# A change to a kernel

A Trainium2 kernel in raw Bass. Each change is traced through the code before it is run; then its result is given, and at the end why.

## The inputs

From the reference program:

~~~python
kernel_name = 'mk_gnn_ffn_d4_gnn_r16_c24d12'
~~~

The reference program's inputs, by name, type and shape:

~~~text
x: float32 [3125, 256]
src: int32 [53125]
dst: int32 [53125]
edge_attr_64: float32 [53125, 64]
edge_weight: float32 [53125]
L0_gnn_W: float32 [256, 256]
L0_gnn_b: float32 [256]
L0_gnn_a_src: float32 [1, 8, 32]
L0_gnn_a_trg: float32 [1, 8, 32]
L0_ffn_Wr: float32 [256, 8]
L0_ffn_br: float32 [8]
L0_ffn_W1: float32 [8, 256, 512]
L0_ffn_b1: float32 [8, 512]
L0_ffn_W2: float32 [8, 512, 256]
L0_ffn_b2: float32 [8, 256]
L0_ffn_gamma: float32 [256]
L0_ffn_beta: float32 [256]
L1_gnn_weight: float32 [256, 256]
L1_ffn_router_w1: float32 [256, 128]
L1_ffn_router_b1: float32 [128]
L1_ffn_router_w2: float32 [128, 6]
L1_ffn_router_b2: float32 [6]
L1_ffn_expert_w1: float32 [6, 256, 256]
L1_ffn_expert_b1: float32 [6, 256]
L1_ffn_expert_w2: float32 [6, 256, 256]
L1_ffn_expert_b2: float32 [6, 256]
L1_ffn_expert_w3: float32 [6, 256, 256]
L1_ffn_expert_b3: float32 [6, 256]
L2_gnn_W1: float32 [256, 256]
L2_gnn_b1: float32 [256]
L2_gnn_W2: float32 [256, 256]
L2_gnn_b2: float32 [256]
L2_gnn_W3: float32 [256, 256]
L2_gnn_b3: float32 [256]
L2_ffn_router_w: float32 [32, 256]
L2_ffn_router_b: float32 [32]
L2_ffn_W1: float32 [32, 256, 64]
L2_ffn_b1: float32 [32, 64]
L2_ffn_W2: float32 [32, 64, 256]
L2_ffn_b2: float32 [32, 256]
L3_gnn_W1: float32 [320, 256]
L3_gnn_b1: float32 [256]
L3_gnn_W2: float32 [256, 256]
L3_gnn_b2: float32 [256]
L3_gnn_Wg: float32 [320, 256]
L3_gnn_bg: float32 [256]
L3_gnn_gamma: float32 [256]
L3_gnn_beta: float32 [256]
L3_ffn_gamma: float32 [256]
L3_ffn_beta: float32 [256]
L3_ffn_Wr: float32 [256, 8]
L3_ffn_br: float32 [8]
L3_ffn_W1: float32 [8, 256, 512]
L3_ffn_b1: float32 [8, 512]
L3_ffn_W2: float32 [8, 512, 256]
L3_ffn_b2: float32 [8, 256]
~~~

## The kernel

This version passes the check below. Parts that the changes do not touch are left out, as marked.

~~~python
from contextlib import ExitStack
import concourse.bass as bass
from concourse import mybir
F32 = mybir.dt.float32
I32 = mybir.dt.int32
ALU = mybir.AluOpType
ACT = mybir.ActivationFunctionType
X = mybir.AxisListType.X
RMAX = bass.bass_isa.ReduceOp.max
P = 128
NT = 25
N = P * NT
# ... lines 13 to 15 left out
NCH = 416
# ... lines 17 to 29 left out
RUN = NCH
# ... lines 31 to 41 left out
        self.sem = sem
        self.base = 0
    def at(self, n):
        return n + self.base
# ... lines 46 to 111 left out
def build_in(nc, io, out, ctx):
    def sb(name, shape, dt=F32, c=ctx):
        return c.enter_context(nc.sbuf_tensor(name, shape, dt))
    def sig(name):
        return Signal(ctx.enter_context(nc.semaphore(name)))
# ... lines 117 to 120 left out
    stage = sb("stage", [128, RING, 512])
    ident = sb("ident", [128, 128])
    iota = sb("iota", [EC, EC])
    ones = sb("ones", [128, 128])
    src_i = sb("src_i", [EC, NCH], I32)
    dloc = sb("dloc", [EC, NCH])
    ew = sb("ew", [EC, NCH])
    base_i = sb("base_i", [1, NCH // ER, ER], I32)
    dinv = sb("dinv", [P, NT])
    stats = sb("stats", [P, NT, 6])
    small = sb("small", [P, 8, NT])
    ps = ctx.enter_context(nc.psum_tensor("ps", [128, 8, 512], F32))
    off_base = sb("off_base", [128, NCH])
    eps1 = sb("eps1", [128, 1])
    eps2 = sb("eps2", [128, 1])
    upper = sb("upper", [P, P])
    ids = sb("ids", [P, 2, NT])
    spare_rows = sb("spare_rows", [P, 2, TSMAX])
    early = ctx.enter_context(ExitStack())
    cell = sb("cell", [128, RUN], I32, early)
    times_seen = sb("times_seen", [128, RUN], F32, early)
    head = sb("head", [128, 1], F32, early)
    g = Signals(sig)
    gath = [sig(f"gathered{j}") for j in range(AL * ER)]
    tgt_in = [sig(f"targets{h}") for h in range(AL)]
    row_in = [sig(f"target_rows{h}") for h in range(AL)]
    store = [sig(f"row_store{j}") for j in range(RING)]
    wload = [sig(f"weights{e}") for e in range(8)]
    counted = sig("counted")
    reads = [0]
    def starts(eng, ns, m):
        reads[0] += 1
        regs = [eng.alloc_register(f"window{reads[0]}_{r}") for r in range(ER)]
        ns.load(regs, base_i[0:1, bass.ds(m, 1), :].rearrange("p a r -> p (a r)"))
        return [ns.snap(r, donate=True, min_val=0, max_val=N - 1) for r in regs]
    def dram(name, shape):
        return nc.dram_tensor(name, shape, F32).ap()
    t_att = dram("t_att", [N, AROW])
    t_tgt = dram("t_tgt", [N + EC, 2 * HEADS])
    t_row = dram("t_row", [N, D])
    t_dst = dram("t_dst", [128, RUN])
    t_cells = dram("t_cells", [N * CW + 128 * RUN, 1])
    t_count = t_cells[0:N * CW, :].rearrange("(s w) a -> s (w a)", w=CW)
    t_diag = t_cells[0:N * (CW + 1), :].rearrange("(i w) a -> i (w a)", w=CW + 1)[:, 0:1]
    t_edge = dram("t_edge", [N, 2 * D])
    t_back = dram("t_back", [2 * N + TSMAX * P, D])
    t_slot = dram("t_slot", [(NT + 31) * P, D])
    merges = [(k, k >> i) for k in (2 << e for e in range(SORT.bit_length() - 1)) for i in range(1, k.bit_length())]
    LATE_SORT = 28
    def sort_step(dve, keys, m):
        k, j = merges[m]
        ways = min(2, SORT // k)
        buffers = lambda q: (keys if q < LATE_SORT else stage)[:, q % 2, :]
        old, new = (buffers(m + h).rearrange("p (b d m a r) -> p b d m a r", d=ways, m=k // (2 * j), a=2, r=j) for h in range(2))
        if m > 0:
            dve.wait_ge(g.sorted.sem, g.sorted.at(sorted_by(m)))
        for d in range(ways):
            lower, upper = old[:, :, d, :, 0, :], old[:, :, d, :, 1, :]
            nc.vector.tensor_tensor(new[:, :, d, :, d, :], lower, upper, ALU.min).then_inc(g.sorted.sem, 1)
            nc.vector.tensor_tensor(new[:, :, d, :, 1 - d, :], lower, upper, ALU.max).then_inc(g.sorted.sem, 1)
    def sorted_by(m):
        return sum(2 * min(2, SORT // k) for k, _ in merges[:m])
    COUNT_STEPS = 9
    def count_cells(dve):
        ch, c0 = g.sorted, sorted_by(len(merges))
        found = stage[:, len(merges) % 2, 0:RUN]
        fresh = stage[:, 1 - len(merges) % 2, 0:RUN]
        trash, again = stage[:, 2, 0:RUN], stage[:, 3, 0:RUN]
        dve.wait_ge(ch.sem, ch.at(c0))
        nc.vector.memset(again[:, 0:1], 0.0).then_inc(ch.sem, 1)
        nc.vector.memset(fresh[:, RUN - 1:RUN], 1.0).then_inc(ch.sem, 1)
        nc.vector.tensor_tensor(again[:, 1:RUN], found[:, 1:RUN], found[:, 0:RUN - 1], ALU.is_equal).then_inc(ch.sem, 1)
        nc.vector.tensor_tensor(fresh[:, 0:RUN - 1], found[:, 1:RUN], found[:, 0:RUN - 1], ALU.not_equal).then_inc(ch.sem, 1)
        dve.wait_ge(ch.sem, ch.at(c0 + 4))
        nc.vector.tensor_tensor_scan(times_seen[:], again, ones[:, 0:1].to_broadcast([128, RUN]), 0.0, ALU.mult, ALU.add).then_inc(ch.sem, 1)
        nc.vector.tensor_tensor(found, found, trash, ALU.subtract).then_inc(ch.sem, 1)
        dve.wait_ge(ch.sem, ch.at(c0 + 6))
        nc.vector.tensor_tensor(found, found, fresh, ALU.mult).then_inc(ch.sem, 1)
        dve.wait_ge(ch.sem, ch.at(c0 + 7))
        nc.vector.tensor_tensor(found, found, trash, ALU.add).then_inc(ch.sem, 1)
# ... lines 201 to 214 stand in the diff
    def count_loops(dve, c0):
        ch = g.chain
        number, near = stage[:, 0, 0:RUN], stage[:, 1, 0:RUN]
        dve.wait_ge(g.sorted.sem, g.sorted.at(sorted_by(len(merges)) + COUNT_STEPS))
        nc.vector.tensor_copy(number, cell[:]).then_inc(ch.sem, 1)
        dve.wait_ge(ch.sem, ch.at(c0 + 1))
        nc.vector.tensor_scalar(near, number, 1.0 / (CW + 1), ROUND, ALU.mult, ALU.add).then_inc(ch.sem, 1)
        dve.wait_ge(ch.sem, ch.at(c0 + 2))
        nc.vector.tensor_scalar(near, near, ROUND, float(CW + 1), ALU.subtract, ALU.mult).then_inc(ch.sem, 1)
        dve.wait_ge(ch.sem, ch.at(c0 + 3))
        nc.vector.tensor_tensor(near, near, number, ALU.is_equal).then_inc(ch.sem, 1)
        dve.wait_ge(ch.sem, ch.at(c0 + 4))
        nc.vector.tensor_tensor(times_seen[:], times_seen[:], near, ALU.add).then_inc(ch.sem, 1)
    def write_loops(sp, first, tiles):
        with nc.allow_non_contiguous_dma(reason="one cell of each row"):
            sp.dma_start(t_diag[bass.ds(P * first, P * tiles), :].rearrange("(t p) a -> p (t a)", p=P), ones[:, 0:tiles]).then_inc(g.diagonal.sem, 16)
    def meanwhile(block, many):
        @block.gpsimd
        def _(pool):
            count_edges(pool, many)
    def normalize(tag, src, gamma=None, beta=None, to_xn=False, to_featT=False, table=None, scale=None, add_to_x=False, count=0):
        with ExitStack() as c:
            gb = sb(tag + "_gb", [P, 2, D], F32, c) if gamma is not None else None
            mean2, diff, m2, var, sd, rstd, mean = (small[:, k, :] for k in range(7))
            PRE = NT + 6
            PER = 2 if gamma is not None else 0
            LOT_STEPS = RING + 3
            with nc.Block() as block:
                if count:
                    meanwhile(block, count)
                @block.sync
                def _(sp):
                    if gamma is not None:
                        sp.dma_start(gb[:, 0, :], gamma.partition_broadcast(P)).then_inc(g.loaded.sem, 16)
                        sp.dma_start(gb[:, 1, :], beta.partition_broadcast(P)).then_inc(g.loaded.sem, 16)
                    if table is not None:
                        def body(i, first):
                            for j in range(RING):
                                sp.wait_ge(g.rows_ready.sem, g.rows_ready.at(RING * i + j + 1))
                                sp.dma_start(table[bass.ds(P * RING * i + P * j, P), :], stage[0:P, j, 0:D]).then_inc(store[j].sem, 16)
                        rounds(sp, NT // RING, body)
                        for j in range(RING):
                            sp.wait_ge(store[j].sem, store[j].at(16 * NT // RING))
                @block.vector
                def _(dve):
                    ch = g.chain
                    def stat(i, first):
                        for j in range(RING):
                            nc.vector.bn_stats(stats[:, bass.ds(RING * i + j, 1), :], src[:, bass.ds(RING * i + j, 1), :]).then_inc(ch.sem, 1)
                    rounds(dve, NT // RING, stat)
                    dve.wait_ge(ch.sem, ch.at(NT))
                    nc.vector.tensor_tensor(mean2, stats[:, :, 1], stats[:, :, 4], ALU.add).then_inc(ch.sem, 1)
                    nc.vector.tensor_tensor(diff, stats[:, :, 1], stats[:, :, 4], ALU.subtract).then_inc(ch.sem, 1)
                    nc.vector.tensor_tensor(m2, stats[:, :, 2], stats[:, :, 5], ALU.add).then_inc(ch.sem, 1)
                    dve.wait_ge(ch.sem, ch.at(NT + 3))
                    nc.vector.tensor_tensor(var, diff, diff, ALU.mult).then_inc(ch.sem, 1)
                    nc.vector.tensor_scalar(mean, mean2, 0.5, None, ALU.mult).then_inc(ch.sem, 1)
                    dve.wait_ge(ch.sem, ch.at(NT + 5))
                    nc.vector.scalar_tensor_tensor(var, var, D / 4.0, m2, ALU.mult, ALU.add).then_inc(g.pool_step.sem, 1)
                    dve.wait_ge(g.pool_step.sem, g.pool_step.at(1))
                    nc.vector.tensor_scalar(var, var, 1.0 / D, EPS, ALU.mult, ALU.add).then_inc(ch.sem, 1)
                    dve.wait_ge(g.act_step.sem, g.act_step.at(1))
                    nc.vector.reciprocal(rstd, sd).then_inc(g.pool_step.sem, 1)
                    dve.wait_ge(g.pool_step.sem, g.pool_step.at(2))
                    if scale is not None:
                        nc.vector.tensor_tensor(rstd, rstd, scale[:], ALU.mult).then_inc(g.pool_step.sem, 1)
                        dve.wait_ge(g.pool_step.sem, g.pool_step.at(3))
                    if gamma is not None:
                        dve.wait_ge(g.loaded.sem, g.loaded.at(32))
                    def body(i, first):
                        for j in range(RING):
                            n = RING * i + j
                            st = stage[0:P, j, 0:D]
                            if not first:
                                if to_xn:
                                    dve.wait_ge(g.xn_copied.sem, g.xn_copied.at(n - RING + 1))
                                if to_featT:
                                    dve.wait_ge(g.turned.sem, g.turned.at(n - RING + 1))
                                if table is not None:
                                    dve.wait_ge(store[j].sem, store[j].at(16 * i))
# ... lines 295 to 504 left out
    def begin(hst, own, shift, top, zeros, sums):
# ... lines 506 to 513 left out
        with ExitStack() as c:
            keys = sb("keys", [128, 2, SORT], F32, c)
            trash = sb("trash", [128, RUN], F32, c)
            dst_i = sb("dst_i", [EC, 2, NCH], I32, c)
            dst_f = sb("dst_f", [EC, 2, NCH], F32, c)
            run_i = sb("run_i", [128, 2, RUN], I32, c)
            run_f = sb("run_f", [128, 2, RUN], F32, c)
            spot = sb("spot", [128, RUN], F32, c)
# ... lines 522 to 534 left out
            with nc.Block() as block:
                @block.gpsimd
                def _(pool):
                    nc.gpsimd.iota(part[:, 0:1], [[0, 1]], base=0, channel_multiplier=1, allow_small_or_imprecise_dtypes=True)
                    nc.gpsimd.iota(trash[:], [[128, RUN]], base=N * CW, channel_multiplier=1, allow_small_or_imprecise_dtypes=True)
# ... lines 540 to 553 left out
                    def clear(t0, t1):
                        for t in range(t0, t1):
                            pool.dma_start(cells_of(t), zeros_wide(zeros)).then_inc(counted.sem, 16)
# ... lines 557 to 561 left out
                def _(dve):
# ... lines 563 to 603 left out
                    def prepare_keys(n):
                        if n == 0:
                            link(nc.vector.tensor_scalar(spot[:], dst, head[:], part[:, 1:2], ALU.is_equal, ALU.mult))
                        elif n == 1:
                            link(nc.vector.tensor_tensor(spot[:], spot[:], dst, ALU.add))
                        elif n == 2:
                            mark(nc.vector.tensor_copy(keys[:, 0, RUN:SORT], trash[:, 0:SORT - RUN]))
                            link(nc.vector.scalar_tensor_tensor(keys[:, 0, 0:RUN], src, float(CW), spot[:], ALU.mult, ALU.add))
# ... lines 612 to 648 left out
                    mark(nc.vector.tensor_copy(stage[:, 2, 0:RUN], trash[:]))
# ... lines 650 to 723 left out
        g.xn_copied.passed(2 * NT), g.agg_ready.passed(1), g.runs_in.passed(32), counted.passed(16 * EARLY_CLEARS)
        for s in store:
            s.passed(16 + 16 * NT // RING)
    def gathers(pool, table, rows, ring, free, beside=None):
        for n in range(NCH):
# ... lines 729 to 731 left out
            nc.gpsimd.indirect_dma_start(out=rows[:, j, :], out_offset=None, in_=table,
                                         in_offset=bass.IndirectOffsetOnAxis(ap=src_i[:, n:n + 1], axis=0)).then_inc(gath[j].sem, 16)
# ... lines 734 to 744 left out
    def att_pass(own, hst, shift, top, sums, zeros):
        LOTS = AL
        with ExitStack() as c:
            R = LOTS * ER
# ... lines 749 to 760 left out
            with nc.Block() as block:
# ... lines 762 to 765 left out
                def _(sp):
                    def body(m, i, h, first):
# ... lines 768 to 774 left out
                        if h == LOTS - 1:
                            if first:
                                sp.wait_ge(counted.sem, counted.at(0))
# ... lines 778 to 1058 left out
                            turn_row(pe, t, ZB)
                        if t + AHEAD < NT:
                            weigh(t + AHEAD)
                        if 1 <= t <= NT:
                            hidden(t - 1)
                        if t >= 2:
                            last = logits(t - 2).then_inc(g.tile_ready.sem, 1)
                @block.vector
                def _(dve):
                    chain = Chain(dve, g.chain)
                    def rows(i):
                        scales(dve, chain, i, i, offset=False)
                        for t in lot_of(i):
                            nc.vector.tensor_scalar(xn[:, t, :], xres[:, t, :], small[:, 3, t:t + 1], small[:, 5, t:t + 1], ALU.subtract, ALU.mult).then_inc(g.xn_copied.sem, 1)
                    for i in range(NLOT):
                        for t in lot_of(i):
                            dve.wait_ge(g.agg_ready.sem, g.agg_ready.at(t + 1))
                            nc.vector.tensor_tensor(xres[:, t, :], xres[:, t, :], ps[:, AB + t % ABANKS, 0:D], ALU.add).then_inc(g.added.sem, 1)
                        dve.wait_ge(g.added.sem, g.added.at(RING * (i + 1)))
                        moments(chain, i, lambda t: xres[:, t, :])
                        if i > 0:
                            rows(i - 1)
                    rows(NLOT - 1)
                    dve.wait_ge(g.tile_ready.sem, g.tile_ready.at(NT))
                    nc.vector.tensor_tensor(L, ps[:, LB, 0:NT * E].rearrange("p (t e) -> p t e", e=E), rb2[:].unsqueeze(1).to_broadcast([P, NT, E]), ALU.add)
                    marked.append(chain.count)
                @block.scalar
                def _(act):
                    def relu(t):
                        act.wait_ge(g.hid_ready.sem, g.hid_ready.at(t + 1))
                        if t >= RING:
                            act.wait_ge(g.tile_ready.sem, g.tile_ready.at(t - RING + 1))
                        nc.scalar.activation(rh[:, t % RING, :], ps[:, HB + t % 2, 0:P], ACT.Relu, bias=rb1[:]).then_inc(g.relu_done.sem, 1)
                    deviation(act, 0, 0)
                    for i in range(NLOT):
                        if i + 1 < NLOT:
                            deviation(act, i + 1, i + 1)
                        for t in lot_of(i):
                            turned_row(act, t, ZB)
                            if t >= 1:
                                relu(t - 1)
                    relu(NT - 1)
        g.chain.passed(marked.pop())
        for s in (g.agg_ready, g.added, g.xn_copied, g.turned, g.evicted, g.hid_ready, g.relu_done, g.tile_ready):
            s.passed(NT)
        g.var_ready.passed(NLOT), g.sd_ready.passed(NLOT)
    def convolutions():
        LAYERS = 3
        NQ = len(QUARTERS)
        SP_LOT = 5
        LOADS = NT * NQ + NT // SP_LOT
        with ExitStack() as c:
            other = sb("cv_other", [P, NT, D], F32, c)
            cells = sb("cv_cells", [128, CR, CWID], F32, c)
            w = sb("cv_w", [128, LAYERS, KD, D], F32, c)
            b = sb("cv_b", [P, LAYERS, D], F32, c)
            own_head = sb("cv_head", [128, N], F32, c)
            shared = sb("cv_shared", [128, 2, D], F32, c)
            h = sb("cv_h", [P, 4, D], F32, c)
            feats = (xn, other)
            def source(l):
                return feats[l % 2]
            def part(q, half):
                t0, nt = QUARTERS[q]
                wide = min(nt * P, REAL - t0 * P)
                cut = (0, (wide + 1) // 2, wide)
                return slice(cut[half], cut[half + 1])
            def bank(q, k, half):
                return 4 * (q % 2) + 2 * k + half
            def tile_bank(q, i):
                return 4 * (q % 2) + i % 4
            def tile_number(l, q, i):
                return NT * l + QUARTERS[q][0] + i
            def part_number(l, q, k, half):
                return 4 * (NQ * l + q) + 2 * k + half
            def load_number(l, q, s):
                return LOADS * l + NT * q + (NT // SP_LOT if q > 0 else 0) + s
            with nc.Block() as block:
                @block.gpsimd
                def _(pool):
# ... lines 1139 to 1145 stand in the diff
                        sp.dma_start(dst, src).then_inc(wload[n % CR].sem, 16)
                    for l in range(LAYERS):
                        for q, (t0, nt) in enumerate(QUARTERS):
                            if q == 1:
                                sp.dma_start(w[:, l], halves(io[f"L2_gnn_W{l + 1}"])).then_inc(g.loaded.sem, 16)
                                sp.dma_start(b[:, l, :], io[f"L2_gnn_b{l + 1}"].partition_broadcast(P)).then_inc(g.loaded.sem, 16)
                            for s in range(NT):
                                n = load_number(l, q, s)
                                load(n, cells[:, n % CR, 0:nt * P], t_count[s * P:(s + 1) * P, t0 * P:(t0 + nt) * P])
                            if q == 0:
                                for m in range(NT // SP_LOT):
                                    n = load_number(l, 0, NT + m)
                                    load(n, cells[:, n % CR, 0:SP_LOT * 128].rearrange("p (s r) -> p s r", s=SP_LOT),
                                         t_count[SP_LOT * m * P:SP_LOT * (m + 1) * P, N:CW].rearrange("(s p) r -> p s r", p=P))
                @block.tensor
                def _(pe):
                    def products(l, q, s):
                        n = load_number(l, q, s)
                        pe.wait_ge(wload[n % CR].sem, wload[n % CR].at(16 * (n // CR + 1)))
                        if l > 0 and q == 0:
                            pe.wait_ge(g.chain.sem, g.chain.at(2 * (NT * (l - 1) + s + 1)))
                        for k in range(KD):
                            for half in range(2):
                                if q == 1 and s == 0 and bank(q, k, half) == 7:
                                    pe.wait_ge(g.relu_done.sem, g.relu_done.at(2 * l + 2))
                                at = part(q, half)
                                mm = nc.tensor.matmul(ps[:, bank(q, k, half), 0:at.stop - at.start], source(l)[:, s, k * 128:(k + 1) * 128],
                                                      cells[:, n % CR, at], start=(s == 0), stop=False)
                        mm.then_inc(g.used.sem, 1)
                    def shared_products(l):
                        if l > 0:
                            pe.wait_ge(g.chain.sem, g.chain.at(2 * tile_number(l - 1, NQ - 1, QUARTERS[NQ - 1][1] - 1) + 1))
                        for m in range(NT // SP_LOT):
                            n = load_number(l, 0, NT + m)
                            pe.wait_ge(wload[n % CR].sem, wload[n % CR].at(16 * (n // CR + 1)))
                            for r in range(SP_LOT):
                                s = SP_LOT * m + r
                                for k in range(KD):
                                    mm = nc.tensor.matmul(ps[:, 4 + k, 0:128], source(l)[:, s, k * 128:(k + 1) * 128],
                                                          cells[:, n % CR, r * 128:(r + 1) * 128], start=(s == 0), stop=(s == NT - 1))
                            mm.then_inc(g.used.sem, 1)
                    def shared_turned(l):
                        pe.wait_ge(g.relu_done.sem, g.relu_done.at(2 * l + 1))
                        for k in range(KD):
                            mm = nc.tensor.transpose(ps[:, 7, k * 128:(k + 1) * 128], shared[:, 0, k * 128:(k + 1) * 128], ident[:])
                        mm.then_inc(g.core_ready.sem, 1)
                    def close(l, q):
                        c0 = QUARTERS[q][0] * P
                        if l == 0 and q == 0:
                            pe.wait_ge(g.gate_done.sem, g.gate_done.at(2))
                        for k in range(KD):
                            for half in range(2):
                                at = part(q, half)
                                nc.tensor.matmul(ps[:, bank(q, k, half), 0:at.stop - at.start], shared[:, 1, k * 128:(k + 1) * 128],
                                                 own_head[:, c0 + at.start:c0 + at.stop], start=False, stop=True).then_inc(g.agg_ready.sem, 1)
                    def weigh(l, q, i):
                        n = tile_number(l, q, i)
                        pe.wait_ge(g.loaded.sem, g.loaded.at(32 * (l + 1)))
                        pe.wait_ge(g.evicted.sem, g.evicted.at(4 * (NQ * l + q + 1)))
                        if i >= 4:
                            pe.wait_ge(g.chain.sem, g.chain.at(2 * (n - 4) + 1))
                        t = QUARTERS[q][0] + i
                        for k in range(KD):
                            mm = nc.tensor.matmul(ps[:, tile_bank(q, i), 0:D], featT[:, k, t * P:(t + 1) * P], w[:, l, k, :], start=(k == 0), stop=(k == KD - 1))
                        mm.then_inc(g.y_ready.sem, 1)
                    for l in range(LAYERS):
                        for q in range(NQ):
                            before = (l, q - 1) if q > 0 else (l - 1, NQ - 1)
                            begin = 14 if q == 1 else 8
                            for s in range(NT):
                                if s == 0 and (l, q) != (0, 0) and (l, q) != (0, 1):
                                    bl, bq = (l, q - 2) if q > 1 else (l - 1, NQ + q - 2)
                                    pe.wait_ge(g.chain.sem, g.chain.at(2 * tile_number(bl, bq, QUARTERS[bq][1] - 1) + 1))
                                products(l, q, s)
                                if q == 1 and s == 5:
                                    close(l, 0)
                                i = s - begin
                                if before[0] >= 0 and 0 <= i < QUARTERS[before[1]][1]:
                                    weigh(before[0], before[1], i)
                            if q == 0:
# ... lines 1226 to 1267 left out
        for n, sem in enumerate(wload):
# ... lines 1269 to 1273 left out
    def collect_and_project(place):
        with ExitStack() as c:
# ... lines 1276 to 1281 left out
            with nc.Block() as block:
                @block.gpsimd
                def _(pool):
                    for t in range(NT):
                        nc.gpsimd.indirect_dma_start(out=y[:, t // RING, t % RING, :], out_offset=None, in_=t_slot,
                                                     in_offset=bass.IndirectOffsetOnAxis(ap=place[:, 0, t:t + 1], axis=0)).then_inc(gath[t // RING].sem, 16)
# ... lines 1288 to 1876 left out
    def expert_tiles(E, TS, take_row, put_row, expert, leads, LD, hidden, last, every=0, affine=None, wake=0):
# ... lines 1878 to 1880 left out
        R = 4
# ... lines 1882 to 1905 left out
        with nc.Block() as block:
            @block.gpsimd
            def _(pool):
                def rows_in(n):
# ... lines 1910 to 1912 left out
                    nc.gpsimd.indirect_dma_start(out=xd[:, j, :], out_offset=None, in_=t_row,
                                                 in_offset=bass.IndirectOffsetOnAxis(ap=take_row[:, n:n + 1], axis=0)).then_inc(gath[R + j].sem, 16)
                def rows_out(n):
                    pool.wait_ge(g.y_done.sem, g.y_done.at(n + 1))
                    nc.gpsimd.indirect_dma_start(out=t_back, out_offset=bass.IndirectOffsetOnAxis(ap=put_row[:, n:n + 1], axis=0),
                                                 in_=y[:, n % R, :], in_offset=None).then_inc(gath[n % R].sem, 16)
# ... lines 1919 to 2046 left out
    def load_back(sp, y, picks, lots=range(NLOT)):
# ... lines 2048 to 2078 left out
    def collect_and_norm(pw):
        with ExitStack() as c:
            y = sb("cn_y", [P, YR, RING, D], F32, c)
            with nc.Block() as block:
                @block.gpsimd
                def _(pool):
                    count_edges(pool, RUN)
# ... lines 2086 to 2299 left out
def kernel(**inputs):
# ... lines 2301 to 2308 left out
    for name in _INS:
# ... lines 2310 to 2312 left out
        elif name == "x":
            a = _np.pad(a, ((0, N - REAL), (0, 0)))
        elif name == "edge_attr_64":
            a = _np.pad(a, ((0, NCH * EC - a.shape[0]), (0, 0))).reshape(NCH // 2, 2, EC, 64).transpose(0, 1, 3, 2).reshape(NCH // 2, 128, EC)
        elif name in turned:
# ... lines 2318 to 2321 left out
    for name in ("src", "dst"):
        a = _np.ascontiguousarray(arrays["in_" + name].T.reshape(128, RUN))
# ... lines 2324 to 2329 left out
~~~

## The check

Each version is built for the chip and then run in the instruction-level simulator with its race detector on. The run must end, and the outputs must be finite and agree with the reference within bounds. A version can fail by a data race, a semaphore race, a deadlock, NaN or inf, wrong values, a read of memory that it has not written, or a refusal by the build. The simulator fills memory that was never written with NaN and refuses most reads of bytes that still belong to an earlier tile.

## Change 1, to the kernel above

~~~diff
--- before.py
+++ after.py
@@ -201,14 +201,18 @@
         dve.wait_ge(ch.sem, ch.at(c0 + 8))
         nc.vector.tensor_copy(cell[:], found).then_inc(ch.sem, 1)
     seen = [0]
+    PACE = 3
+    placed = [sig(f"placed{j}") for j in range(PACE)]
     marked = []
     def count_edges(pool, many):
         for c in range(seen[0], min(RUN, seen[0] + many)):
             if c == 0:
                 pool.wait_ge(counted.sem, counted.at(0))
                 pool.wait_ge(g.cleared.sem, g.cleared.at(0))
+            if c >= PACE:
+                pool.wait_ge(placed[c % PACE].sem, placed[c % PACE].at(16 * (c // PACE)))
             nc.gpsimd.indirect_dma_start(out=t_cells, out_offset=bass.IndirectOffsetOnAxis(ap=cell[:, c:c + 1], axis=0),
-                                         in_=times_seen[:, c:c + 1], in_offset=None).then_inc(counted.sem, 16)
+                                         in_=times_seen[:, c:c + 1], in_offset=None).then_inc(placed[c % PACE].sem, 16)
         seen[0] = min(RUN, seen[0] + many)
     LOOP_STEPS = 5
     ROUND = float(1 << 23)
@@ -1139,7 +1143,8 @@
                     nc.gpsimd.iota(own_head[:], [[1, N]], base=0, channel_multiplier=0, allow_small_or_imprecise_dtypes=True).then_inc(g.pool_step.sem, 1)
                 @block.sync
                 def _(sp):
-                    sp.wait_ge(counted.sem, counted.at(16 * RUN))
+                    for j in range(PACE):
+                        sp.wait_ge(placed[j].sem, placed[j].at(16 * ((RUN - j + PACE - 1) // PACE)))
                     def load(n, dst, src):
                         if n >= CR:
                             sp.wait_ge(g.used.sem, g.used.at(n - CR + 1))
~~~

### Trace

1. The diff, hunk by hunk.
 - Hunk 1a adds `PACE = 3` and three semaphores, `placed0` to `placed2`, made by `sig` from `ctx`.
 - Hunk 1b adds, in `count_edges`, a Pool wait on `placed[c % PACE]` for every `c >= 3`.
 - Hunk 1c moves the scatter's increment from `counted` to `placed[c % PACE]`. The addresses `t_cells`, `cell[:, c:c+1]` and `times_seen[:, c:c+1]` are unchanged.
 - Hunk 2 replaces the SP wait on `counted.at(16 * RUN)` in `convolutions` with three waits on `placed`.

2. New names. `sig` is defined at the top of `build_in`, before the new line, and enters the semaphore in `ctx`, not in `early`. It therefore outlives `cell` and `times_seen`. `convolutions` is nested in the same function, so `placed` and `PACE` are in scope there. Three more semaphores count against the 256 on the core, of which some are reserved; the full total depends on omitted lines, but the printed lists are short (`wload` has 8, for example). No printed name collides with `placed0..2`.

3. Pool waits by hand. Can a wait ask for more than has been issued?
 - c = 0, 1, 2: no new wait; each semaphore gets one DMA of 16.
 - c = 3: waits `placed[0] >= 16*1`; c = 0 supplied exactly that.
 - c = 4: `placed[1] >= 16`, from c = 1.
 - c = 200: slot 2, `16*66 = 1056`; the earlier members 2, 5, ..., 197 number 66.
 - c = 415: slot 1, `16*138 = 2208`; 1, 4, ..., 412 number 138.

 Every threshold equals what earlier scatters on that slot deliver. DMA completion needs nothing from Pool's later instructions, so no cycle closes here.

4. Is a `placed` wait one that different increments can meet? The Trainium skill on DMA warns that two DMAs in flight on one semaphore can fill each other's count. Here the next DMA on a slot issues only after that slot's full earlier count has arrived, so at most one is in flight per semaphore. A threshold of 16k is reachable only when all k have landed.

5. Splitting across blocks. `count_edges` is called in pieces, through `meanwhile` and directly, and finally with `RUN` in `collect_and_norm`. `seen[0]` carries c over in Python, so slot and threshold follow the global c: a piece that starts at c = 100 waits on slot 1 for 16*33, and 1, 4, ..., 97 number 33. The slots are never rebased, since no `passed` is printed for them, so `at` adds a base of 0. The counts agree across calls.

6. Final SP waits. `(RUN - j + PACE - 1) // PACE` with RUN = 416 gives 418//3 = 139, 417//3 = 139 and 416//3 = 138. The sum is 416. The members are 0..414, 1..415 and 2..413 in steps of 3: 139, 139 and 138. Each wait equals the final count of its semaphore, so SP neither hangs nor reads early. All three stand before the first `load` of `t_count`.

7. What did `counted` carry besides the scatters? `clear` also increments it, and `counted.passed(16 * EARLY_CLEARS)` puts those in the base. The c = 0 wait `counted.at(0)` still asks for that base, and only clears supply it now. The same holds for SP's `counted.at(0)` in `att_pass`. SP's final wait no longer names the clears directly. Pool waited for `counted` and `g.cleared` before issuing c = 0, and all scatters follow that wait in Pool's order. Their completion carries the order to SP, so the zero writes stay ahead of the reads.

8. Does any wait remain that needs `counted` above its base? The only printed line that did is the one replaced. The other printed waits use `at(0)`. No printed line is left starving.

9. Scatter data. Columns issue under the same first-use waits, and repeated cells are still replaced by `trash` numbers in `count_cells` before `cell` is written, so unordered neighbours do not hit the same real cell. With three in flight the overlap is smaller than before. The diagonal's ordering lies in omitted lines, and no printed wait for it is removed.

10. Reuse of `cell` and `times_seen` after `early` closes: the close itself is omitted. The source reads now finish no later in Pool's order than before, except possibly the last three, which the SP waits cover at the same place as the old one. Neighbours on Pool, gathers and row scatters on `gath`, touch none of the new semaphores.

11. Weighing. No fault follows from the printed lines. The riskiest new access is SP's first read of `t_count` without the single total; the three waits 139, 139 and 138 times 16 close it. What remains is the semaphore total and omitted uses of `counted`. The forecast is a pass, with slower issue on Pool.

Verdict before the run: it passes the check (chance of passing: 92 in 100).

### Result

The version passed the check.

## Why change 1 passed

A near version failed with a semaphore race:

~~~text
SemaphoreRace: Pool (I-14494) waits for semaphore $188 counted >= 144, which can be met by Pool (I-14485) (incremented it to 144) and also by Pool (I-14491) (incremented it to 176): on hardware the wait may pass after either.
~~~

From that version to this one:

~~~diff
--- before.py
+++ after.py
@@ -202,4 +202,6 @@
         nc.vector.tensor_copy(cell[:], found).then_inc(ch.sem, 1)
     seen = [0]
+    PACE = 3
+    placed = [sig(f"placed{j}") for j in range(PACE)]
     marked = []
     def count_edges(pool, many):
@@ -208,8 +210,8 @@
                 pool.wait_ge(counted.sem, counted.at(0))
                 pool.wait_ge(g.cleared.sem, g.cleared.at(0))
-            elif c >= 3:
-                pool.wait_ge(counted.sem, counted.at(16 * (c - 2)))
+            if c >= PACE:
+                pool.wait_ge(placed[c % PACE].sem, placed[c % PACE].at(16 * (c // PACE)))
             nc.gpsimd.indirect_dma_start(out=t_cells, out_offset=bass.IndirectOffsetOnAxis(ap=cell[:, c:c + 1], axis=0),
-                                         in_=times_seen[:, c:c + 1], in_offset=None).then_inc(counted.sem, 16)
+                                         in_=times_seen[:, c:c + 1], in_offset=None).then_inc(placed[c % PACE].sem, 16)
         seen[0] = min(RUN, seen[0] + many)
     LOOP_STEPS = 5
@@ -1142,5 +1144,6 @@
                 @block.sync
                 def _(sp):
-                    sp.wait_ge(counted.sem, counted.at(16 * RUN))
+                    for j in range(PACE):
+                        sp.wait_ge(placed[j].sem, placed[j].at(16 * ((RUN - j + PACE - 1) // PACE)))
                     def load(n, dst, src):
                         if n >= CR:
~~~

The rule comes from the message, and the Trainium skill on DMA gives the same one: DMAs in flight on one semaphore can fill each other's count, so a partial wait does not say which has landed.

The near version paced scatters with `counted.at(16 * (c - 2))` while every scatter incremented `counted`. Its message names a wait for 144, an increment to 144 and a later one to 176. The gap of 32 is two further scatters, already issued when the wait stands, so either can supply the count.

In this version the place most likely to break is the same Pool wait. `placed[c % PACE].at(16 * (c // PACE))` asks for all the earlier scatters on that slot, and the next one on it is issued only afterwards. Each `placed` semaphore thus has one DMA in flight, and its threshold has one meaning.

The final SP waits ask for 139, 139 and 138 times 16, together 416 scatters. The kernel before the change shared `counted` among the scatters too, but its printed waits on it asked only for the base, `at(0)`, which the scatters do not supply, or for the whole total, `16 * RUN`, which no subset can meet.

On a chip. No chip run of this version is shown, and a pass in the simulator leaves that open.

The trace in hindsight. The forecast was right. Step 4 decided it: the slot's next DMA issues only after the slot's full count, so at most one is in flight per semaphore. Steps 3, 5 and 6 recount correctly: 66, 138 and 33 earlier scatters, and totals of 139, 139 and 138. Steps 2 and 10 lean on left-out lines, for the semaphore total and for the closing of `early`; step 9 leaves the diagonal's order to left-out lines. The pass settles the last two for the simulator only. The "slower issue on Pool" in step 11 is not settled by the result, which gives no time.

To carry over. When DMAs are paced by a partial count, check whether later DMAs already issued raise the same semaphore; with one semaphore per in-flight slot, recount each slot's threshold and its final total.
